# Moving the mask of the second query tile's row-maximum scores from a TensorE matmul to a fused VectorE add-and-reduce

A Trainium2 kernel in raw Bass, reviewed for correctness before it was run.

## The reference

~~~python
import numpy as np
import jax
import jax.numpy as jnp
def _softmax(x, axis=-1):
    return jax.nn.softmax(x, axis=axis)
def _gelu(x):
    return jax.nn.gelu(x, approximate=True)
def _silu(x):
    return jax.nn.silu(x)
def _sigmoid(x):
    return jax.nn.sigmoid(x)
def _layernorm(x, axis=-1, eps=1e-05):
    m = jnp.mean(x, axis=axis, keepdims=True)
    v = jnp.var(x, axis=axis, keepdims=True)
    return (x - m) / jnp.sqrt(v + eps)
def _scatter_add(tgt, idx, src, axis=0):
    return tgt.at[idx].add(src)
def _segment_sum(src, seg, n):
    return jax.ops.segment_sum(src, seg, n)
kernel_name = 'mk_decoder_postln_d1_seqx_r4_727fcc'
def setup_inputs(seed: int=0):
    np.random.seed(seed)
    _w = jnp.asarray
    def _rec_inputs():
        import jax
        import jax.numpy as jnp
        _rk = jax.random.key(seed)
        x = -0.0002928 + 1 * jax.random.normal(jax.random.fold_in(_rk, 1), (8, 256, 256), jnp.float32)
        _lenS = 256 - jax.random.randint(jax.random.fold_in(_rk, 7), (8,), 0, max(1, 256 // 4) + 1, jnp.int32)
        _lenS2 = 256 - jax.random.randint(jax.random.fold_in(_rk, 8), (8,), 0, max(1, 256 // 4) + 1, jnp.int32)
        _ctx_1024P = jax.random.normal(jax.random.fold_in(_rk, 11), (8, 16, 256), jnp.float32)
        _ctx_1024c = jax.random.dirichlet(jax.random.fold_in(_rk, 511), 0.3 * jnp.ones((16,), jnp.float32), (8, 256))
        _ctx_1024t = jnp.einsum('bsk,bkd->bsd', _ctx_1024c, _ctx_1024P)
        _ctx_1024t = _ctx_1024t * jax.lax.rsqrt(jnp.mean(jnp.square(_ctx_1024t)) + 1e-12) * 0.953939
        ctx_1024 = -1.39393e-06 + 0.999914 * (_ctx_1024t + 0.3 * jax.random.normal(jax.random.fold_in(_rk, 611), (8, 256, 256), jnp.float32))
        return (x, ctx_1024)
    x, ctx_1024 = _rec_inputs()
    def _L0_attn_setup():
        import jax, jax.numpy as jnp
        import numpy as np
        B, T, D = (2, 512, 256)
        H, W = (16, 64)
        HD = D // H
        key = jax.random.key(seed)
        ks = jax.random.split(key, 5)
        s = 0.02
        return {'x': jax.random.normal(ks[0], (B, T, D), dtype=jnp.float32), 'Wqkv': jax.random.normal(ks[1], (3 * D, D), dtype=jnp.float32) * s, 'bqkv': jax.random.normal(ks[2], (3 * D,), dtype=jnp.float32) * s, 'Wo': jax.random.normal(ks[3], (D, D), dtype=jnp.float32) * s, 'bo': jax.random.normal(ks[4], (D,), dtype=jnp.float32) * s}
    _L0_attn_all = _L0_attn_setup()
    _L0_attn_in = {k: v for k, v in _L0_attn_all.items() if k in ('Wqkv', 'bqkv', 'Wo', 'bo')}
    del _L0_attn_all
    def _L0_xattn_setup():
        import jax, jax.numpy as jnp
        import numpy as np
        NUM_HEADS = 16
        EMBED = 256
        ATTN = 256
        HEAD_DIM = ATTN // NUM_HEADS
        NEG = -2.0 ** 32 + 1.0
        LN_EPS = 1e-05
        def _layer_norm(x, gamma, beta):
            mu = jnp.mean(x, axis=-1, keepdims=True)
            var = jnp.mean(jnp.square(x - mu), axis=-1, keepdims=True)
            return (x - mu) * jax.lax.rsqrt(var + LN_EPS) * gamma + beta
        key = jax.random.key(seed)
        ks = jax.random.split(key, 12)
        B, S = (2, 512)
        scale_in = 1.0 / np.sqrt(EMBED)
        return {'query': jax.random.normal(ks[0], (B, S, EMBED), jnp.float32), 'key': jax.random.normal(ks[1], (B, S, EMBED), jnp.float32), 'value': jax.random.normal(ks[2], (B, S, EMBED), jnp.float32), 'Wq': jax.random.normal(ks[3], (EMBED, ATTN), jnp.float32) * scale_in, 'bq': jnp.zeros((ATTN,), jnp.float32), 'Wk': jax.random.normal(ks[4], (EMBED, ATTN), jnp.float32) * scale_in, 'bk': jnp.zeros((ATTN,), jnp.float32), 'Wv': jax.random.normal(ks[5], (EMBED, ATTN), jnp.float32) * scale_in, 'bv': jnp.zeros((ATTN,), jnp.float32), 'gamma': jnp.ones((ATTN,), jnp.float32), 'beta': jnp.zeros((ATTN,), jnp.float32)}
    _L0_xattn_all = _L0_xattn_setup()
    _L0_xattn_in = {k: v for k, v in _L0_xattn_all.items() if k in ('Wq', 'bq', 'Wk', 'bk', 'Wv', 'bv', 'gamma', 'beta')}
    del _L0_xattn_all
    def _L0_ffn_setup():
        import jax, jax.numpy as jnp
        import numpy as np
        NUM_GROUPS = 2
        EXPERT_CAPACITY = 160
        NUM_SELECTED = 2
        key = jax.random.key(seed)
        k1, k2, k3, k4 = jax.random.split(key, 4)
        B, S, H, E, F = (4, 512, 256, 8, 1024)
        return {'input_emb': jax.random.normal(k1, (B, S, H), dtype=jnp.float32), 'w_router': jax.random.normal(k2, (H, E), dtype=jnp.float32) * 0.02, 'wi': jax.random.normal(k3, (E, H, F), dtype=jnp.float32) * 0.02, 'wo': jax.random.normal(k4, (E, F, H), dtype=jnp.float32) * 0.02}
    _L0_ffn_all = _L0_ffn_setup()
    _L0_ffn_in = {k: v for k, v in _L0_ffn_all.items() if k in ('w_router', 'wi', 'wo')}
    del _L0_ffn_all
    return {'x': x, 'ctx_1024': ctx_1024, 'L0_attn_Wqkv': _L0_attn_in['Wqkv'], 'L0_attn_bqkv': _L0_attn_in['bqkv'], 'L0_attn_Wo': _L0_attn_in['Wo'], 'L0_attn_bo': _L0_attn_in['bo'], 'L0_xattn_Wq': _L0_xattn_in['Wq'], 'L0_xattn_bq': _L0_xattn_in['bq'], 'L0_xattn_Wk': _L0_xattn_in['Wk'], 'L0_xattn_bk': _L0_xattn_in['bk'], 'L0_xattn_Wv': _L0_xattn_in['Wv'], 'L0_xattn_bv': _L0_xattn_in['bv'], 'L0_xattn_gamma': _L0_xattn_in['gamma'], 'L0_xattn_beta': _L0_xattn_in['beta'], 'L0_ffn_w_router': _L0_ffn_in['w_router'], 'L0_ffn_wi': _L0_ffn_in['wi'], 'L0_ffn_wo': _L0_ffn_in['wo']}
def reference(x, ctx_1024, L0_attn_Wqkv, L0_attn_bqkv, L0_attn_Wo, L0_attn_bo, L0_xattn_Wq, L0_xattn_bq, L0_xattn_Wk, L0_xattn_bk, L0_xattn_Wv, L0_xattn_bv, L0_xattn_gamma, L0_xattn_beta, L0_ffn_w_router, L0_ffn_wi, L0_ffn_wo):
    import jax
    import jax.numpy as jnp
    def _L0_attn_ref(x, Wqkv, bqkv, Wo, bo):
        import jax, jax.numpy as jnp
        import numpy as np
        B, T, D = (2, 512, 256)
        H, W = (16, 64)
        HD = D // H
        b, t, d = x.shape
        qkv = x @ Wqkv.T + bqkv
        qkv = qkv.reshape(b, t, 3, H, HD)
        q = jnp.transpose(qkv[:, :, 0], (0, 2, 1, 3))
        k = jnp.transpose(qkv[:, :, 1], (0, 2, 1, 3))
        v = jnp.transpose(qkv[:, :, 2], (0, 2, 1, 3))
        scores = jnp.einsum('bhid,bhjd->bhij', q, k) / jnp.sqrt(jnp.float32(HD))
        i = jnp.arange(t)[:, None]
        j = jnp.arange(t)[None, :]
        mask = (j <= i) & (j >= i - (W - 1))
        scores = jnp.where(mask, scores, -jnp.inf)
        probs = jax.nn.softmax(scores, axis=-1)
        y = jnp.einsum('bhij,bhjd->bhid', probs, v)
        y = jnp.transpose(y, (0, 2, 1, 3)).reshape(b, t, d)
        return y @ Wo.T + bo
    def _L0_xattn_ref(query, key, value, Wq, bq, Wk, bk, Wv, bv, gamma, beta):
        import jax, jax.numpy as jnp
        import numpy as np
        NUM_HEADS = 16
        EMBED = 256
        ATTN = 256
        HEAD_DIM = ATTN // NUM_HEADS
        NEG = -2.0 ** 32 + 1.0
        LN_EPS = 1e-05
        def _layer_norm(x, gamma, beta):
            mu = jnp.mean(x, axis=-1, keepdims=True)
            var = jnp.mean(jnp.square(x - mu), axis=-1, keepdims=True)
            return (x - mu) * jax.lax.rsqrt(var + LN_EPS) * gamma + beta
        B, S, _ = query.shape
        H, D = (NUM_HEADS, HEAD_DIM)
        q = jax.nn.relu(query @ Wq + bq)
        k = jax.nn.relu(key @ Wk + bk)
        v = jax.nn.relu(value @ Wv + bv)
        qh = q.reshape(B, S, H, D)
        kh = k.reshape(B, S, H, D)
        vh = v.reshape(B, S, H, D)
        scores = jnp.einsum('bqhd,bkhd->bhqk', qh, kh) / jnp.sqrt(jnp.float32(D))
        causal = jnp.tril(jnp.ones((S, S), jnp.bool_))
        scores = jnp.where(causal[None, None], scores, jnp.float32(NEG))
        probs = jax.nn.softmax(scores, axis=-1)
        out = jnp.einsum('bhqk,bkhd->bqhd', probs, vh).reshape(B, S, H * D)
        out = out + q
        return _layer_norm(out, gamma, beta)
    def _L0_ffn_ref(input_emb, w_router, wi, wo):
        import jax, jax.numpy as jnp
        import numpy as np
        NUM_GROUPS = 2
        EXPERT_CAPACITY = 160
        NUM_SELECTED = 2
        B, S, H = input_emb.shape
        E = w_router.shape[1]
        G = NUM_GROUPS
        T = B * S // G
        C = EXPERT_CAPACITY
        K = NUM_SELECTED
        x = input_emb.reshape(G, T, H)
        router_logits = jnp.einsum('gth,he->gte', x.astype(jnp.float32), w_router.astype(jnp.float32))
        router_probs = jax.nn.softmax(router_logits, axis=-1)
        gate, idx = jax.lax.top_k(router_probs, K)
        mask = jax.nn.one_hot(idx, E, dtype=jnp.float32)
        mask_kt = jnp.swapaxes(mask, 1, 2).reshape(G, K * T, E)
        pos = jnp.cumsum(mask_kt, axis=1) * mask_kt - 1.0
        pos = jnp.swapaxes(pos.reshape(G, K, T, E), 1, 2)
        disp_k = jax.nn.one_hot(pos, C, dtype=jnp.float32) * mask[..., None]
        dispatch = disp_k.sum(axis=2)
        combine = jnp.einsum('gtk,gtkec->gtec', gate, disp_k)
        expert_in = jnp.einsum('gtec,gth->egch', dispatch, x)
        h = jax.nn.relu(jnp.einsum('egch,ehf->egcf', expert_in, wi))
        expert_out = jnp.einsum('egcf,efh->egch', h, wo)
        y = jnp.einsum('gtec,egch->gth', combine, expert_out)
        return y.reshape(B, S, H)
    x = _layernorm(x + _L0_attn_ref(x, L0_attn_Wqkv, L0_attn_bqkv, L0_attn_Wo, L0_attn_bo), axis=-1)
    x = _layernorm(x + _L0_xattn_ref(x, ctx_1024, ctx_1024, L0_xattn_Wq, L0_xattn_bq, L0_xattn_Wk, L0_xattn_bk, L0_xattn_Wv, L0_xattn_bv, L0_xattn_gamma, L0_xattn_beta), axis=-1)
    x = _layernorm(x + _L0_ffn_ref(x, L0_ffn_w_router, L0_ffn_wi, L0_ffn_wo), axis=-1)
    return x
_drawn_inputs = setup_inputs
def setup_inputs(seed=0):
    import zlib
    import numpy as np
    out = dict(_drawn_inputs(seed))
    spreads = {'L0_xattn_bq': (0.0, 0.1),
     'L0_xattn_bk': (0.0, 2.0),
     'L0_xattn_bv': (0.0, 0.1),
     'L0_xattn_gamma': (1.0, 0.2),
     'L0_xattn_beta': (0.0, 0.1)}
    factors = {'L0_attn_bqkv': 5.039}
    for name, (base, spread) in spreads.items():
        noise = np.random.default_rng([zlib.crc32(name.encode()), seed]).standard_normal(out[name].shape)
        drawn = base * np.exp(spread * noise) if base else spread * noise
        out[name] = jnp.asarray(drawn.astype(out[name].dtype))
    for name, factor in factors.items():
        out[name] = (out[name] * factor).astype(out[name].dtype)
    return out
~~~

## The kernel before

This version passed the check below.

Parts that the change does not touch are left out, as marked.

~~~python
from contextlib import ExitStack
import concourse.bass as bass
from concourse import mybir
F32 = mybir.dt.float32
BF16 = mybir.dt.bfloat16
U32 = mybir.dt.uint32
ALU = mybir.AluOpType
ACT = mybir.ActivationFunctionType
AX = mybir.AxisListType.X
P = 128
B, T, D = 8, 256, 256
H, HD, WIN = 16, 16, 64
C = D // P
HC = H // C
QT = T // P
NT = B * QT
G = H // 4
Q_SLOTS = (0, 1, 0, 1, 2, 0)
K_SLOTS = (0, 0, 1, 1, 0, 2)
SIDE = len(Q_SLOTS) * 16
KR = 6 * HD
MR = 3
KEYS0 = {"s": 192, "c": 256}
JOBS = 3 * G
E, TOPK, CAP, F = 8, 2, 160, 1024
GROUPS = 2
GB = B // GROUPS
GT = NT // GROUPS
FC = F // P
REST = CAP - P
ZW = 2 * D // 8
NG = E * TOPK * GT
ROW = D + 4
TOKENS = NT * P
NO_TOKEN = 1e9
ID, GATE, ID4 = D, D + 1, D + 2
BAD = 4096.0
NEG = -3.0e38
EPS = 1e-5
UNITS = [("s", 0), ("s", 1), ("s", 2), ("s", 3), ("c", 0), ("s", 4), ("c", 1), ("s", 5), ("c", 2), ("s", 6), ("c", 3), ("s", 7),
         ("c", 4), ("c", 5), ("c", 6), ("c", 7)]
UNIT_OF = {u: k for k, u in enumerate(UNITS)}
PAIRS = 4
TOK = 3
X1S = 4
WSLOTS = 4
XES = 5
X_SLOT = (0, 1, 2, 3, 0, 1, 2, 0)
X_TURN = (1, 1, 1, 1, 2, 2, 2, 3)
X_BEFORE = {4: 0, 5: 1, 6: 2, 7: 4}
LOADS = ((-20, 0), (-17.3, 1), (-16, 2), (-5, 3), (-4, 4), (2, 5), (6, 6), (14, 7), (22, 8), (26, 9))
PASSES = [(e, 0) for e in range(E)] + [(e, 1) for e in reversed(range(E))]
def first_slot(k):
    return JOBS * k + (2 if k >= 4 else 0)
def in_order():
# ... lines 56 to 58 left out
    for k, (layer, b) in enumerate(UNITS):
# ... lines 60 to 69 left out
        else:
# ... lines 71 to 73 left out
            for at, name in ((-19, "KC"), (-18, "CK"), (late - 11.5, "XC"), (late - 10.2, "QC"), (late - 9.2, "SC"), (late - 6, "XA"), (10, "VC"),
                             (33.3, "FQ"), (34.4, "R1"), (35.2, "L1"), (37, "R2"), (37.7, "L2")):
                add(n0 + at, name, k)
            for at, name in ((38.4, "XS"), (38.5, "XR"), (40, "RT")) if b == B - 1 else ((39.4, "XS"), (39.5, "XR"), (40.9, "RT")):
                add(n0 + at, name, k)
        for j in range(JOBS):
            add(n0 + j, "N", k, j)
# ... lines 81 to 86 left out
        add(n0 + 32.9, "YB", k)
    for at, i in LOADS:
        add(at, "LD", i)
    for n in range(GROUPS):
        end = first_slot(UNIT_OF[("c", (n + 1) * GB - 1)]) + 41
        for at, name in ((0, "GA"), (1, "GP"), (2, "GC"), (3, "GD")):
            add(end + at, name, n)
        for i in range(TOPK * GT):
            add(end + 3.1 + 0.75 * i, "GS", n, i)
# ... lines 96 to 112 left out
    for c in range(GB):
        add(begin[E] + 4.2 + 0.1 * c, "FL", 0, c)
        for at, name in ((2.6, "FM"), (2.8, "FR"), (4.5, "FF"), (4.6, "FN"), (4.9, "FS")):
            add(begin[E + 1 + c] + at, name, 0, c)
        add(begin[-1] + 1.6 + 0.01 * c, "FL", 1, c)
        for at, name in ((0, "FM"), (0.1, "FR"), (1.3, "FF"), (1.4, "FN"), (1.5, "FS")):
            add(begin[-1] + 2 + c + at, name, 1, c)
    return [seg[2:] for seg in sorted(plan)]
PLAN = in_order()
WORK_SEGS = ("QS", "KS", "VS", "KC", "XC", "QC", "VC", "FQ", "XR", "RT", "MT", "YA", "YB", "Y2", "WO", "GP", "XT", "H0", "H1", "H2", "EY")
WB = 3
WORK_TURN = {seg[0:2]: (i % WB, i // WB) for i, seg in enumerate(seg for seg in PLAN if seg[0] in WORK_SEGS)}
def weights_of(i):
    e = i if i < E else 2 * WSLOTS + 3 - i
    return e, e % WSLOTS
def weight_turn(e, n):
    return 1 if e < WSLOTS and n == 0 else 2 if e >= WSLOTS else 3
def attention_and_experts(nc: bass.Bass, a, out):
    with ExitStack() as ctx:
        def sb(name, shape, dt=F32):
            return ctx.enter_context(nc.sbuf_tensor(name, shape, dt))
        def sem(name):
            return ctx.enter_context(nc.semaphore(name))
        def sems(name, n):
            return [sem(f"{name}{i}") for i in range(n)]
        work = [ctx.enter_context(nc.psum_tensor(f"work{i}", [P, 512], F32)) for i in range(WB)]
        nat = [ctx.enter_context(nc.psum_tensor(f"nat{i}", [P, 512], F32)) for i in range(2)]
        byk = [ctx.enter_context(nc.psum_tensor(f"byk{i}", [P, 512], F32)) for i in range(2)]
        pv = ctx.enter_context(nc.psum_tensor("pv", [P, 512], F32))
        ident = sb("ident", [P, P])
        identb = sb("identb", [P, P], BF16)
        causal_q = sb("causal_q", [P, 1, P], BF16)
        window_q = sb("window_q", [P, 1, P], BF16)
        window_q1 = sb("window_q1", [P, 1, 192], BF16)
        causal_k = sb("causal_k", [P, 1, P], BF16)
        window_k0 = sb("window_k0", [P, 1, 192], BF16)
        window_k1 = sb("window_k1", [P, 1, P], BF16)
        mq0 = {"s": window_q, "c": causal_q}
        mq1 = {"s": window_q1, "c": causal_q}
        mk0 = {"s": window_k0, "c": causal_k}
        mk1 = {"s": window_k1, "c": causal_k}
        ws = sb("ws", [P, C, 3 * D])
        woT = sb("woT", [P, C, D])
        wc = {n: sb(f"w{n}_c", [P, C, D]) for n in "qkv"}
        bias = sb("bias", [P, 4 * C])
        rows = sb("rows", [P, 5, D])
        bv = {"s": rows[:, 0, :], "c": rows[:, 1, :]}
        bo, gamma, beta = (rows[:, i, :] for i in (2, 3, 4))
        wr = sb("wr", [P, C, 8])
        xres = sb("xres", [P, NT, ROW])
        xT = sb("xT", [P, TOK, C, T])
        cT = sb("cT", [P, TOK, C, T])
        fq = sb("fq", [P, X1S, C, T])
        fk = sb("fk", [P, C, T])
        resq = sb("resq", [P, C, T])
        res_sk = sb("res_sk", [P, C, T])
        resk = sb("resk", [P, C, T])
        parts = {k: sb(f"parts_{k}", [P, 2, 3, C, T], BF16) for k in "qk"}
        PAIR_U = H * T
        arena = sb("arena", [P, PAIRS * PAIR_U])
        stack = {}
        for i in range(PAIRS):
            for n, side in enumerate("qk"):
                at = i * PAIR_U + n * PAIR_U // 2
                stack[side, i] = arena[:, at:at + PAIR_U // 2].bitcast(BF16).rearrange("p (h t) -> p h t", h=H)
        vone = {layer: sb(f"v_{layer}", [P, 2, QT, H, 32]) for layer in "sc"}
        negm = sb("negm", [P, 2, QT, H])
        rm = sb("rm", [P, QT, H])
        mp = sb("mp", [P, 2, QT, P], BF16)
# ... lines 182 to 218 left out
        def flat(tile, names):
            return tile[tuple([slice(None)] * len(tile.shape))].rearrange(f"p {names} -> p ({names})")
        no_rows = flat(fq, "s c t")[:, X1S * C * T - 4 * ROW:]
        wi, wo = [], []
        for i in range(WSLOTS):
            at = i * PAIR_U
            wi.append(arena[:, at:at + C * F].rearrange("p (c n) -> p c n", c=C))
            wo.append(arena[:, at + C * F:at + PAIR_U].rearrange("p (c n) -> p c n", c=FC))
        hT = [flat(xT, "s c t")[:, 0:FC * CAP].rearrange("p (f t) -> p f t", f=FC), flat(ws, "c n")[:, 0:FC * CAP].rearrange("p (f t) -> p f t", f=FC)]
        xe = [flat(vone["s"], "s t h d")[:, i * 2 * ROW:(i + 1) * 2 * ROW].rearrange("p (t d) -> p t d", t=2) for i in range(3)]
# ... lines 229 to 235 left out
        x_dram = nc.dram_tensor("expert_x", [E * GROUPS * CAP, ROW], F32).ap()
        y_dram = nc.dram_tensor("token_y", [TOKENS + P + P // 4, D], F32).ap()
# ... lines 238 to 289 left out
        def _(sp):
# ... lines 291 to 311 left out
            def side_k(k, n, layer, b):
                stack_side("k", k)
                if k < PAIRS:
                    if k == 0:
                        sp.wait_ge(pool_cols, 1)
                    sp.dma_start(stack["k", k][KR:KR + MR, :, :].rearrange("p h t -> p (h t)").rearrange("p (a b) -> p a b", b=P),
                                 onesb[0:MR, :].unsqueeze(1).broadcast_to([MR, H * T // P, P])).then_inc(ones_in[k], 16)
            def MT(k, n, layer, b):
                emptied(sp, "MT", k)
# ... lines 321 to 323 left out
            def EL(x, _, layer, b):
# ... lines 325 to 338 left out
                sp.dma_start(xe[x % XES][:, 0, :], x_dram[row:row + P, :]).then_inc(xe_in[x % XES], 16)
                sp.dma_start(xe[x % XES][:, 1, :], x_dram[row + P:row + CAP, :].unsqueeze(0).broadcast_to([P // REST, REST, ROW]))\
                    .then_inc(xe_in[x % XES], 16)
            out_v = out.rearrange("b (t p) d -> p (b t) d", p=P)
# ... lines 343 to 357 left out
            sp.wait_ge(out_stored, 16 * B)
        @block.tensor
        def _(pe):
            def work_job(name, k, emit):
# ... lines 362 to 364 left out
            def transposes(bank, srcs):
                for i, src in enumerate(srcs):
                    last = nc.tensor.transpose(bank[:, i * P:(i + 1) * P], src, ident[:, :])
                return last
            def by_feature(bank, w, m0, tokens):
                for m in range(C):
                    for c in range(C):
                        last = nc.tensor.matmul(bank[:, m * T:(m + 1) * T], w[:, c, m0 + m * P:m0 + (m + 1) * P], tokens[:, c, :],
                                                start=(c == 0), stop=(c == C - 1))
                return last
            def by_token(bank, w, n0, tokens):
                for t in range(QT):
                    for c in range(C):
                        last = nc.tensor.matmul(bank[:, t * D:(t + 1) * D], tokens[:, c, t * P:(t + 1) * P], w[:, c, n0:n0 + D],
                                                start=(c == 0), stop=(c == C - 1))
                return last
            def QS(k, n, layer, b):
                if b == 0:
                    pe.wait_ge(ws_in, 16)
                pe.wait_ge(x_in[X_SLOT[b]], 16 * X_TURN[b])
                work_job("QS", k, lambda bank: by_feature(bank, ws, 0, x_T(b)))
            def KS(k, n, layer, b):
                work_job("KS", k, lambda bank: by_feature(bank, ws, D, x_T(b)))
            def VS(k, n, layer, b):
                if b == 0:
                    pe.wait_ge(w_s_v_in, 16)
                work_job("VS", k, lambda bank: by_token(bank, ws, 2 * D, x_T(b)))
            def KC(k, n, layer, b):
                if b == 0:
                    pe.wait_ge(wc_in["k"], 16)
                pe.wait_ge(c_in[b % TOK], 16 * (b // TOK + 1))
                work_job("KC", k, lambda bank: by_feature(bank, wc["k"], 0, cT[:, b % TOK, :, :]))
            def VC(k, n, layer, b):
                if b == 0:
                    pe.wait_ge(wc_in["v"], 16)
                work_job("VC", k, lambda bank: by_token(bank, wc["v"], 0, cT[:, b % TOK, :, :]))
            def XC(k, n, layer, b):
                pe.wait_ge(x1_ready, b + 1)
                work_job("XC", k, lambda bank: transposes(
                    bank, [x1[:, b % X1S, t, c * P:(c + 1) * P] for c in range(C) for t in range(QT)]))
            def QC(k, n, layer, b):
                if b == 0:
                    pe.wait_ge(wc_in["q"], 16)
                emptied(pe, "XC", k)
                work_job("QC", k, lambda bank: by_feature(bank, wc["q"], 0, x1_T))
            def bank_scores(bank, mask, heads, w, at, emit_pair):
                mw = mask.shape[2]
                nc.tensor.matmul(bank[:, 0:heads * w].rearrange("p (h t) -> p h t", t=w)[:, :, at:at + mw], identb[:, :],
                                 mask[:, :, :].broadcast_to([P, heads, mw]), start=True, stop=False, skip_group_check=True)
                for i in range(heads):
                    lhsT, rhs = emit_pair(i)
                    last = nc.tensor.matmul(bank[:, i * w:(i + 1) * w], lhsT, rhs, start=False, stop=(i == heads - 1), skip_group_check=True)
                return last
            def N(k, j, layer, b):
                q, ks = stack["q", k % PAIRS], stack["k", k % PAIRS]
                if j == 0:
                    if k == 0:
                        pe.wait_ge(masks_ready, 1)
                    pe.wait_ge(stacked["q"][k % PAIRS], SIDE * (k // PAIRS + 1))
                    pe.wait_ge(stacked["k"][k % PAIRS], SIDE * (k // PAIRS + 1))
                job = JOBS * k + j
                wait(pe, nat_free[job % 2], job // 2)
                g, i = divmod(j, 3)
                bank = nat[job % 2]
                if i == 0:
                    h0 = 4 * g
                    last = bank_scores(bank, mq0[layer], 4, P, 0, lambda h: (q[0:KR, h0 + h, 0:P], ks[0:KR, h0 + h, 0:P]))
                else:
                    h0, w = 4 * g + 2 * (i - 1), KEYS0[layer]
                    last = bank_scores(bank, mq1[layer], 2, w, w - mq1[layer].shape[2],
                                       lambda h: (q[0:KR, h0 + h, P:T], ks[0:KR, h0 + h, T - w:T]))
                last.then_inc(nat_full[job % 2], 1)
            def MT(k, n, layer, b):
                pe.wait_ge(mp_ready, k + 1)
                def emit(bank):
                    o = bank[:, :].bitcast(BF16)
                    for t in range(QT):
                        last = nc.tensor.transpose(o[:, t * P:(t + 1) * P], mp[:, k % 2, t, :], identb[:, :])
                    return last
                work_job("MT", k, emit)
            def T_(k, j, layer, b):
                q, ks = stack["q", k % PAIRS], stack["k", k % PAIRS]
                if j == 0:
                    pe.wait_ge(m_rows[k % 2], 16 * MR * (k // 2 + 1))
                    if k < PAIRS:
                        pe.wait_ge(ones_in[k], 16)
                job = JOBS * k + j
                wait(pe, exp_ready, job - 1)
                g, i = divmod(j, 3)
                bank = byk[job % 2]
                if i < 2:
                    h0, w = 4 * g + 2 * i, KEYS0[layer]
                    last = bank_scores(bank, mk0[layer], 2, w, 0, lambda h: (ks[0:KR + MR, h0 + h, 0:P], q[0:KR + MR, h0 + h, 0:w]))
                else:
                    h0 = 4 * g
                    last = bank_scores(bank, mk1[layer], 4, P, 0, lambda h: (ks[0:KR + MR, h0 + h, P:T], q[0:KR + MR, h0 + h, P:T]))
                last.then_inc(byk_full[job % 2], 1)
            def PV(k, g, layer, b):
                pe.wait_ge(exp_ready, JOBS * k + 3 * g + 3)
# ... lines 464 to 471 left out
                for kt in range(QT):
                    for j in range(4):
                        cols, src = ((0, KEYS0[layer]), (0, KEYS0[layer])) if kt == 0 else ((P, T), (256, 384))
                        last = nc.tensor.matmul(pv[32 * j:32 * j + 32, o + cols[0]:o + cols[1]], vone[layer][:, b % 2, kt, 4 * g + j, :],
                                                probs[:, g % 2, j, src[0]:src[1]], start=(kt == 0), stop=(kt == QT - 1),
                                                skip_group_check=True)
                last.then_inc(pv_full, 1)
            def Y1(name, t):
                def handle(k, n, layer, b):
# ... lines 481 to 499 left out
            def RT(k, n, layer, b):
# ... lines 501 to 503 left out
                def emit(bank):
                    for t in range(QT):
                        for c in range(C):
                            last = nc.tensor.matmul(bank[:, t * 8:(t + 1) * 8], x2_T[:, c, t * P:(t + 1) * P], wr[:, c, :],
                                                    start=(c == 0), stop=(c == C - 1))
                    return last
                work_job("RT", k, emit)
            def GP(n, _, layer, b):
# ... lines 512 to 560 left out
        def _(act):
            nc.scalar.preload_act_table_set("natural_log_exp_and_others")
            def two(bank):
                return bank[:, :].rearrange("p (a b) -> p a b", a=2)
            def biased(dst, name, k, first, func):
                bank = computed(act, name, k)
                for m in range(C):
# ... lines 568 to 588 left out
            def KC(k, n, layer, b):
# ... lines 590 to 593 left out
                biased(fk[:, :, :], "KC", k, 3 * C, ACT.Relu).then_inc(released("KC", k), 1)
            def copy_out(name, dst, prior=None):
                def handle(k, n, layer, b):
                    bank = computed(act, name, k)
                    if prior is not None and b > 0:
                        computed(act, prior, UNIT_OF[layer, b - 1])
                    nc.scalar.activation(dst[:, :, :], two(bank), ACT.Copy).then_inc(released(name, k), 1)
                return handle
            def MT(k, n, layer, b):
# ... lines 603 to 605 left out
            def T_(k, j, layer, b):
# ... lines 607 to 609 left out
                if i == 0:
                    wait(act, pv_full, G * k + g - 1)
                act.wait_ge(byk_full[job % 2], job // 2 + 1)
                bank = byk[job % 2]
                if i < 2:
                    dst, src = probs[:, g % 2, 2 * i:2 * i + 2, 0:n0], bank[:, 0:2 * n0].rearrange("p (a b) -> p a b", a=2)
                else:
                    dst, src = probs[:, g % 2, :, 256:384], bank[:, :].rearrange("p (a b) -> p a b", a=4)
                nc.scalar.activation(dst, src, ACT.Exp, scale=0.25).then_inc(exp_ready, 1)
            def PV(k, g, layer, b):
                if g % 2 == 0:
# ... lines 621 to 626 left out
            def rstd_of(norm, number, y, variance, log):
# ... lines 628 to 631 left out
                act.wait_ge(lnv_ready[norm], number + 1)
                nc.scalar.activation(y, log, ACT.Exp, scale=-0.5).then_inc(rstd_ready[norm], 1)
            def R1(k, n, layer, b):
                rstd_of("c", 2 * b, rstd["c"][:, :], mv["c"][:, :, 1], lnv["c"][:, :])
# ... lines 636 to 674 left out
            def clear(k, n, layer, b):
                if b == 0:
                    act.wait_ge(zeros_ready, 1)
                    nc.scalar.dma_start(x_dram.rearrange("(p n a) d -> p n (a d)", p=P, a=4),
                                        no_rows.unsqueeze(1).broadcast_to([P, E * GROUPS * CAP // P // 4, 4 * ROW])).then_inc(cleared, 16)
            def XT(x, _, layer, b):
                bank = computed(act, "XT", x)
# ... lines 682 to 698 left out
            def FN(n, c, layer, _):
                b = n * GB + c
                act.wait_ge(shift_ready, b + 1)
                for t in range(b * QT, (b + 1) * QT):
                    last = nc.scalar.activation(xres[:, t, 0:D], xres[:, t, 0:D], ACT.Identity, bias=last_shift[:, t:t + 1],
                                                scale=last_rstd[:, t:t + 1])
                last.then_inc(out_ready, 1)
            walk({"QS": QS, "KS": KS, "KC": KC, "QC": QC, "XC": copy_out("XC", x1_T), "Y2": copy_out("Y2", yn_T, "WO"),
                  "XR": copy_out("XR", x2_T, "RT"), "MT": MT, "T": T_, "PV": PV, "R1": R1, "R2": R2, "R3": R3, "GC": GC, "XB": clear, "LD": LD, "WL": WL,
                  "XT": XT, "H0": hidden("H0", range(0, 3)), "H2": hidden("H2", range(6, 8)), "FR": FR, "FN": FN})
        @block.vector
        def _(dve):
            V = nc.vector
# ... lines 712 to 739 left out
            def SC(k, n, layer, b):
                dve.wait_ge(part0["q"], k + 1)
                emptied(dve, "QC", k)
                wait(dve, split["q"], k)
                p = [parts["q"][:, k % 2, i, :, :] for i in range(3)]
                link(V.tensor_tensor(resq[:, :, :], fq[:, b % X1S, :, :], p[0], ALU.subtract))
                link(V.tensor_copy(p[1], resq[:, :, :]))
                V.tensor_tensor(p[2], resq[:, :, :], p[1], ALU.subtract).then_inc(split["q"], 1)
            def v_out(name, k, layer, b):
                if b == 0:
                    dve.wait_ge(rows_in, 16)
                if b >= 2:
                    dve.wait_ge(pv_full, G * UNIT_OF[layer, b - 2] + G)
                bank = computed(dve, name, k)
                return V.tensor_tensor(vone[layer][:, b % 2, :, :, 0:HD], bank[:, :].rearrange("p (t h d) -> p t h d", t=QT, h=H),
                                       bv[layer].unsqueeze(1).broadcast_to([P, QT, D]).rearrange("p t (h d) -> p t h d", h=H), ALU.add)
            def VS(k, n, layer, b):
                v_out("VS", k, layer, b).then_inc(released("VS", k), 1)
            def VC(k, n, layer, b):
                v_out("VC", k, layer, b).then_inc(released("VC", k), 1)
            def N(k, j, layer, b):
                job = JOBS * k + j
                g, i = divmod(j, 3)
                bank = nat[job % 2]
                dve.wait_ge(nat_full[job % 2], job // 2 + 1)
                if i == 0:
                    dst, src = negm[:, k % 2, 0, 4 * g:4 * g + 4], bank[:, :].rearrange("p (h k) -> p h k", h=4)
                else:
                    w = KEYS0[layer]
                    dst = negm[:, k % 2, 1, 4 * g + 2 * i - 2:4 * g + 2 * i]
                    src = bank[:, 0:2 * w].rearrange("p (h k) -> p h k", h=2)
                V.tensor_reduce(dst, src, AX, ALU.max, negate=True).then_inc(nat_free[job % 2], 1)
            def MP(k, n, layer, b):
                for i in range(2):
                    dve.wait_ge(nat_free[i], JOBS // 2 * (k + 1))
                if k >= 2:
                    computed(dve, "MT", k - 2)
                m, p = negm[:, k % 2, :, :], [mp[:, k % 2, :, i * H:(i + 1) * H] for i in range(3)]
                link(V.tensor_copy(p[0], m))
                link(V.tensor_tensor(rm[:, :, :], m, p[0], ALU.subtract))
                link(V.tensor_copy(p[1], rm[:, :, :]))
                V.tensor_tensor(p[2], rm[:, :, :], p[1], ALU.subtract).then_inc(mp_ready, 1)
            def moments(layer):
                for t in range(QT):
                    i = V.bn_stats(stats[layer][:, t, :], r[layer][:, t, :])
                link(i)
                for t in range(QT):
                    i = V.bn_aggr(mv[layer][:, t, :], stats[layer][:, t, :])
                i.then_inc(var_ready[layer], 1)
            def newton_step(y, variance, tmp):
                link(V.tensor_tensor(tmp, y, y, ALU.mult))
                link(V.scalar_tensor_tensor(out=tmp, in0=variance, scalar=EPS, in1=tmp, op0=ALU.add, op1=ALU.mult))
                link(V.tensor_scalar(tmp, tmp, -0.5, 1.5, ALU.mult, ALU.add))
                link(V.tensor_tensor(y, y, tmp, ALU.mult))
            def refine(layer, number):
                dve.wait_ge(rstd_ready[layer], number + 1)
                newton_step(rstd[layer][:, :], mv[layer][:, :, 1], newton[:, :])
            def Y1(name, t):
                def handle(k, n, layer, b):
                    bank = computed(dve, name, k)
                    if layer == "s" and b > 0:
                        computed(dve, "Y2", UNIT_OF["s", b - 1])
                    y = bank[:, :].rearrange("p (h d) -> p h d", h=H)
                    link(V.reciprocal(rec[:, t, :], y[:, :, HD]))
                    i = V.tensor_tensor(ynat[layer][:, t, :].rearrange("p (h d) -> p h d", h=H), y[:, :, 0:HD],
                                        rec[:, t, :].unsqueeze(2).broadcast_to([P, H, HD]), ALU.mult)
                    i.then_inc(released(name, k), 1)
                    if layer == "s" and t == QT - 1:
                        emptied(dve, "YA", k)
                        emptied(dve, "YB", k)
# ... lines 810 to 881 left out
            def GC(n, _, layer, b):
# ... lines 883 to 889 left out
                link(V.tensor_tensor(before[:, :], before[:, :], choice[:, n, :], ALU.mult))
                link(V.tensor_reduce(pos[:, n, :], before[:, :].rearrange("p (e kt) -> p kt e", e=E), AX, ALU.add))
                V.tensor_scalar(late[:, n, :], pos[:, n, :], float(CAP), BAD, ALU.is_gt, ALU.mult)
                link(V.tensor_tensor(slot[:, n, :], slot[:, n, :], pos[:, n, :], ALU.add))
                link(V.tensor_tensor(slot[:, n, :], slot[:, n, :], late[:, n, :], ALU.add))
                V.tensor_copy(put[:, n * TOPK * GT:(n + 1) * TOPK * GT], slot[:, n, :]).then_inc(routed, 1)
            def GD(n, _, layer, b):
                tiles = slice(n * GT, (n + 1) * GT)
                dve.wait_ge(expd_ready, n + 1)
                link(V.tensor_reduce(esum[:, tiles], expd[:, tiles, :], AX, ALU.add))
                link(V.reciprocal(esum[:, tiles], esum[:, tiles]))
                V.tensor_tensor(gates[:, tiles, :], expd[:, tiles, 0:TOPK], esum[:, tiles].unsqueeze(2).broadcast_to([P, GT, TOPK]), ALU.mult)\
                    .then_inc(gates_ready, 1)
            def H1(x, _, layer, b):
                bank = computed(dve, "H1", x)
                if x >= 2:
                    computed(dve, "EY", x - 2)
                V.tensor_scalar(hT[x % 2][:, 3:6, :], bank[:, 0:3 * CAP].rearrange("p (f t) -> p f t", f=3), 0.0, None, ALU.max)\
                    .then_inc(released("H1", x), 1)
            def EY(x, _, layer, b):
# ... lines 910 to 913 left out
                if x == 0:
                    dve.wait_ge(pool_cols, 1)
                V.tensor_scalar(target[:, x % 2, 0:1], x_e[:, 0, ID:ID + 1], spare[:, 0:1], None, ALU.min)
                V.tensor_scalar(target[:, x % 2, 1:2], x_e[:, 1, ID4:ID4 + 1], quarter[:, :], spare[:, 1:2], ALU.add, ALU.min).then_inc(targets, 1)
                V.tensor_scalar(ye[x % 2][:, 1, 0:ZW], bank[:, D:D + ZW], x_e[:, 1, GATE:GATE + 1], None, ALU.mult)
                V.tensor_scalar(ye[x % 2][:, 0, :], bank[:, 0:D], x_e[:, 0, GATE:GATE + 1], None, ALU.mult).then_inc(released("EY", x), 1)
            def FM(n, c, layer, _):
                b = n * GB + c
# ... lines 922 to 925 left out
                link(i)
                for t in tiles:
                    i = V.bn_aggr(last_mv[:, t, :], last_stats[:, t, :])
                i.then_inc(var_ready["out"], 1)
            def FF(n, c, layer, _):
                b = n * GB + c
                dve.wait_ge(rstd_ready["out"], b + 1)
                tiles = slice(b * QT, (b + 1) * QT)
                newton_step(last_rstd[:, tiles], last_mv[:, tiles, 1], last_newton[:, tiles])
                V.scalar_tensor_tensor(out=last_shift[:, tiles], in0=last_mv[:, tiles, 0], scalar=-1.0, in1=last_rstd[:, tiles],
                                       op0=ALU.mult, op1=ALU.mult).then_inc(shift_ready, 1)
            walk({"LD": LD, "SQ": SQ, "SK": SK, "SC": SC, "VS": VS, "VC": VC, "N": N, "MP": MP, "YA": Y1("YA", 0), "YB": Y1("YB", 1),
                  "FQ": FQ, "L1": L1, "L2": L2, "WO": WO, "L3": L3, "RT": RT, "GA": GA, "GC": GC, "GD": GD,
                  "H1": H1, "EY": EY, "FM": FM, "FF": FF})
        @block.gpsimd
        def _(pool):
            g_ = nc.gpsimd
            seq = [0]
            def link(ins):
                seq[0] += 1
                ins.then_inc(pool_seq, 1)
                pool.wait_ge(pool_seq, seq[0])
            def keep(m, base, cm, step):
                return g_.affine_select(out=m[:, :, :], in_=m[:, :, :], compare_op=ALU.is_ge, fill=NEG, base=base,
                                        pattern=[[0, 1], [step, m.shape[2]]], channel_multiplier=cm)
            g_.memset(ident[:, :], 0.0)
            g_.memset(identb[:, :], 0.0)
            for m in (causal_q, window_q, window_q1, causal_k, window_k0, window_k1):
                last = g_.memset(m[:, :, :], 0.0)
            link(last)
            g_.affine_select(out=identb[:, :], in_=identb[:, :], compare_op=ALU.not_equal, fill=1.0, base=0,
                             pattern=[[-1, P]], channel_multiplier=1)
            g_.affine_select(out=ident[:, :], in_=ident[:, :], compare_op=ALU.not_equal, fill=1.0, base=0,
                             pattern=[[-1, P]], channel_multiplier=1).then_inc(ident_ready, 1)
            keep(causal_q, 0, 1, -1)
            keep(window_q, 0, 1, -1)
            keep(window_q1, P - WIN, 1, -1)
            keep(causal_k, 0, -1, 1)
            keep(window_k0, 0, -1, 1)
            link(keep(window_k1, 0, -1, 1))
            keep(window_q, WIN - 1, -1, 1)
            keep(window_q1, -1, -1, 1)
            keep(window_k0, WIN - 1, 1, -1)
            keep(window_k1, WIN - 1, 1, -1).then_inc(masks_ready, 1)
            g_.memset(no_rows, NO_TOKEN).then_inc(zeros_ready, 1)
            for j in range(P // REST):
                link(g_.memset(quarter[j * REST:(j + 1) * REST, :], float(j)))
            link(g_.iota(spare[:, 0:1], [[0, 1]], base=TOKENS, channel_multiplier=1, allow_small_or_imprecise_dtypes=True))
            link(g_.iota(spare[:, 1:2], [[0, 1]], base=4 * (TOKENS + P), channel_multiplier=1, allow_small_or_imprecise_dtypes=True))
            g_.memset(onesb[:, :], 1.0).then_inc(pool_cols, 1)
            g_.memset(tri[:, :], 1.0)
            g_.memset(goes_on[:, :], 1.0)
            for n in range(GROUPS):
                g_.memset(gbase[:, n, :], float(n * CAP - 1))
            link(g_.iota(iota_e[:, :], [[1, E]], base=0, channel_multiplier=0, allow_small_or_imprecise_dtypes=True))
            link(g_.memset(goes_on[:, :].rearrange("p (a b) -> p a b", b=TOPK * GT)[:, :, 0:1], 0.0))
            g_.affine_select(out=tri[:, :], in_=tri[:, :], compare_op=ALU.is_ge, fill=0.0, base=0,
                             pattern=[[1, P]], channel_multiplier=-1).then_inc(pool_consts, 1)
            link(g_.memset(xres[:, :, D:ROW], 0.0))
            g_.iota(xres[:, :, ID:ID + 1], [[P, NT], [0, 1]], base=0, channel_multiplier=1, allow_small_or_imprecise_dtypes=True)
            g_.iota(xres[:, :, ID4:ID4 + 1], [[4 * P, NT], [0, 1]], base=0, channel_multiplier=4, allow_small_or_imprecise_dtypes=True)\
                .then_inc(numbered, 1)
            def put_gates(tile, tiles, k):
                g_.tensor_copy(xres[:, tile:tile + tiles, GATE], gates[:, tile:tile + tiles, k]).then_inc(ids_ready, 1)
            def CK(k, n, layer, b):
# ... lines 991 to 997 left out
            def XB(k, n, layer, b):
# ... lines 999 to 1002 left out
                x_b = xres[:, b * QT:(b + 1) * QT, 0:D]
                g_.tensor_tensor(x_b, x_b, bo.unsqueeze(1).broadcast_to([P, QT, D]), ALU.add).then_inc(xb_ready, 1)
            def XA(k, n, layer, b):
                pool.wait_ge(x1_ready, b + 1)
                computed(pool, "XC", k)
                x1_b = x1[:, b % X1S, :, :]
                g_.tensor_tensor(x1_b, x1_b, beta.unsqueeze(1).broadcast_to([P, QT, D]), ALU.add).then_inc(x1b_ready, 1)
            def VC(k, n, layer, b):
                emptied(pool, "VC", k)
                v = vone["c"][:, b % 2, :, :, 0:HD]
                g_.tensor_scalar(v, v, 0.0, None, ALU.max).then_inc(v_ready, 1)
            def GS(n, i, layer, b):
                k, j = divmod(i, GT)
                half = j // (GT // 2)
                tile = n * GT + j
                if i == 0:
# ... lines 1019 to 1025 left out
                    pool.wait_ge(ids_ready, 3 * n + 1)
                if k == 1 and j % (GT // 2) == 0:
                    pool.wait_ge(put_done[0][half], GT // 2 * 16 * (n + 1))
                    put_gates(tile, GT // 2, 1)
                    pool.wait_ge(ids_ready, 3 * n + half + 2)
                col = n * (TOPK * GT) + i
                pool.indirect_dma_start(out=x_dram, out_offset=bass.IndirectOffsetOnAxis(ap=put[:, col:col + 1], axis=0),
                                        in_=xres[:, tile, :], in_offset=None, bounds_check=E * GROUPS * CAP - 1, oob_is_err=False)\
                    .then_inc(put_done[k][half], 16)
            def ES(x, _, layer, b):
# ... lines 1036 to 1041 left out
                pool.indirect_dma_start(out=y_dram, out_offset=bass.IndirectOffsetOnAxis(ap=target[:, x % 2, 0:1], axis=0),
                                        in_=ye[x % 2][:, 0, :], in_offset=None, compute_op=ALU.add).then_inc(y_stored[x % 2], 16)
                pool.indirect_dma_start(out=y_dram.rearrange("n (j d) -> (n j) d", j=4),
                                        out_offset=bass.IndirectOffsetOnAxis(ap=target[:, x % 2, 1:2], axis=0),
                                        in_=ye[x % 2][:, 1, 0:ZW], in_offset=None, compute_op=ALU.add).then_inc(y_stored[x % 2], 16)
            walk({"CK": CK, "XB": XB, "XA": XA, "VC": VC, "GS": GS, "ES": ES})
def by_partition(a):
# ... lines 1049 to 1075 left out
def kernel(**inputs):
# ... lines 1077 to 1081 left out
    for name, array in laid_out({name: np.asarray(array) for name, array in inputs.items()}).items():
        arrays[f"in_{name}"] = np.ascontiguousarray(array)
        a[name] = nc.dram_tensor(f"in_{name}", array.shape, mybir.dt.from_np(array.dtype), kind="ExternalInput").ap()
    out = nc.dram_tensor("out", [B, T, D], F32, kind="ExternalOutput").ap()
# ... lines 1086 to 1089 left out
~~~

## The change

The natural-order score banks for queries 128 to 255 only feed the row maximum, so their mask need not be accumulated in PSUM by an identity matmul. TensorE now writes the bare scores of two heads. VectorE adds a resident bf16 mask, negates and takes the running minimum in one `tensor_tensor_reduce` per head, leaving the negated row maximum in `negm`. A 256-wide `causal_q1` gives the cross-attention layer a mask of full key width, and `after_mask` takes the elementwise result that nobody reads. This removes one matmul from two of every three N jobs.

~~~diff
--- before.py
+++ after.py
@@ -147,9 +147,11 @@
         causal_k = sb("causal_k", [P, 1, P], BF16)
         window_k0 = sb("window_k0", [P, 1, 192], BF16)
         window_k1 = sb("window_k1", [P, 1, P], BF16)
         mq0 = {"s": window_q, "c": causal_q}
-        mq1 = {"s": window_q1, "c": causal_q}
+        causal_q1 = sb("causal_q1", [P, 1, 256], BF16)
+        after_mask = sb("after_mask", [P, 2, 2, 256], BF16)
+        mq1 = {"s": window_q1, "c": causal_q1}
         mk0 = {"s": window_k0, "c": causal_k}
         mk1 = {"s": window_k1, "c": causal_k}
         ws = sb("ws", [P, C, 3 * D])
         woT = sb("woT", [P, C, D])
@@ -407,14 +409,16 @@
                     pe.wait_ge(wc_in["q"], 16)
                 emptied(pe, "XC", k)
                 work_job("QC", k, lambda bank: by_feature(bank, wc["q"], 0, x1_T))
             def bank_scores(bank, mask, heads, w, at, emit_pair):
-                mw = mask.shape[2]
-                nc.tensor.matmul(bank[:, 0:heads * w].rearrange("p (h t) -> p h t", t=w)[:, :, at:at + mw], identb[:, :],
-                                 mask[:, :, :].broadcast_to([P, heads, mw]), start=True, stop=False, skip_group_check=True)
+                if mask is not None:
+                    mw = mask.shape[2]
+                    nc.tensor.matmul(bank[:, 0:heads * w].rearrange("p (h t) -> p h t", t=w)[:, :, at:at + mw], identb[:, :],
+                                     mask[:, :, :].broadcast_to([P, heads, mw]), start=True, stop=False, skip_group_check=True)
                 for i in range(heads):
                     lhsT, rhs = emit_pair(i)
-                    last = nc.tensor.matmul(bank[:, i * w:(i + 1) * w], lhsT, rhs, start=False, stop=(i == heads - 1), skip_group_check=True)
+                    last = nc.tensor.matmul(bank[:, i * w:(i + 1) * w], lhsT, rhs, start=(mask is None and i == 0), stop=(i == heads - 1),
+                                            skip_group_check=True)
                 return last
             def N(k, j, layer, b):
                 q, ks = stack["q", k % PAIRS], stack["k", k % PAIRS]
                 if j == 0:
@@ -430,9 +434,9 @@
                     h0 = 4 * g
                     last = bank_scores(bank, mq0[layer], 4, P, 0, lambda h: (q[0:KR, h0 + h, 0:P], ks[0:KR, h0 + h, 0:P]))
                 else:
                     h0, w = 4 * g + 2 * (i - 1), KEYS0[layer]
-                    last = bank_scores(bank, mq1[layer], 2, w, w - mq1[layer].shape[2],
+                    last = bank_scores(bank, None, 2, w, 0,
                                        lambda h: (q[0:KR, h0 + h, P:T], ks[0:KR, h0 + h, T - w:T]))
                 last.then_inc(nat_full[job % 2], 1)
             def MT(k, n, layer, b):
                 pe.wait_ge(mp_ready, k + 1)
@@ -763,13 +767,18 @@
                 bank = nat[job % 2]
                 dve.wait_ge(nat_full[job % 2], job // 2 + 1)
                 if i == 0:
                     dst, src = negm[:, k % 2, 0, 4 * g:4 * g + 4], bank[:, :].rearrange("p (h k) -> p h k", h=4)
+                    V.tensor_reduce(dst, src, AX, ALU.max, negate=True).then_inc(nat_free[job % 2], 1)
                 else:
                     w = KEYS0[layer]
-                    dst = negm[:, k % 2, 1, 4 * g + 2 * i - 2:4 * g + 2 * i]
-                    src = bank[:, 0:2 * w].rearrange("p (h k) -> p h k", h=2)
-                V.tensor_reduce(dst, src, AX, ALU.max, negate=True).then_inc(nat_free[job % 2], 1)
+                    if job == 1:
+                        dve.wait_ge(masks_ready, 1)
+                    for h in range(2):
+                        head = 4 * g + 2 * i - 2 + h
+                        last = V.tensor_tensor_reduce(out=after_mask[:, job % 2, h, 0:w], in0=bank[:, h * w:(h + 1) * w], in1=mq1[layer][:, 0, :], scale=-1.0,
+                                                      scalar=-NEG, op0=ALU.add, op1=ALU.min, accum_out=negm[:, k % 2, 1, head:head + 1])
+                    last.then_inc(nat_free[job % 2], 1)
             def MP(k, n, layer, b):
                 for i in range(2):
                     dve.wait_ge(nat_free[i], JOBS // 2 * (k + 1))
                 if k >= 2:
@@ -949,9 +958,9 @@
                 return g_.affine_select(out=m[:, :, :], in_=m[:, :, :], compare_op=ALU.is_ge, fill=NEG, base=base,
                                         pattern=[[0, 1], [step, m.shape[2]]], channel_multiplier=cm)
             g_.memset(ident[:, :], 0.0)
             g_.memset(identb[:, :], 0.0)
-            for m in (causal_q, window_q, window_q1, causal_k, window_k0, window_k1):
+            for m in (causal_q, window_q, window_q1, causal_q1, causal_k, window_k0, window_k1):
                 last = g_.memset(m[:, :, :], 0.0)
             link(last)
             g_.affine_select(out=identb[:, :], in_=identb[:, :], compare_op=ALU.not_equal, fill=1.0, base=0,
                              pattern=[[-1, P]], channel_multiplier=1)
@@ -959,8 +968,9 @@
                              pattern=[[-1, P]], channel_multiplier=1).then_inc(ident_ready, 1)
             keep(causal_q, 0, 1, -1)
             keep(window_q, 0, 1, -1)
             keep(window_q1, P - WIN, 1, -1)
+            keep(causal_q1, P, 1, -1)
             keep(causal_k, 0, -1, 1)
             keep(window_k0, 0, -1, 1)
             link(keep(window_k1, 0, -1, 1))
             keep(window_q, WIN - 1, -1, 1)
~~~

## The check

The check is the build for the chip, then a run in the instruction-level simulator with its race detector on. The run must end, and the outputs must be finite and agree with the reference within bounds. The ways it can end:

A. it passes
B. a data race: two accesses to the same memory (SBUF, PSUM or DRAM) that nothing orders, a PSUM bank conflict among them
C. a semaphore race: a wait that different increments can meet, or an increment or clear that is not ordered with a wait and can change what the wait sees
D. deadlock or hang: instructions wait on each other for ever, whether the build finds the cycle, the simulator stops, or the run times out
E. NaN or inf turns up in an output or on the way
F. wrong values: finite, but they differ from the reference by more than the check allows
G. a read of memory that was never written or still holds another tile's data, or an access out of bounds
H. the build refuses the kernel: no space, an operand or instruction that the hardware rules do not allow, or a check of the builder such as low-precision accumulation
I. the chip stops the program with an error

## The review, before the run

**PSUM bits with the mask matmul gone.** With `mask is None`, head 0 uses `start=(mask is None and i == 0)` on columns 0:w, and head 1 uses `start=False` on w:2w. The Trainium skill's PSUM page says a first matmul clears the bits of the whole 2 KiB bank on the quadrants it writes. All 128 output rows are written, so head 1 finds clear bits and overwrites.
- The passing version already relied on this. Its cross-attention mask wrote only columns 128:256 and 384:512, and the score matmuls then wrote 0:128 with `start=False`.
- 2w is 512 or 384, inside one bank. VectorE reads only `bank[:, h * w:(h + 1) * w]`, all of it written.

**nat banks.** VectorE now reads a bank with two instructions, and only the second carries `last.then_inc(nat_free[job % 2], 1)`. One engine completes in order, and the kernel uses the same form in `moments` and `EY`. There is still one increment per job, so `wait(pe, nat_free[job % 2], job // 2)` and MP's `JOBS // 2 * (k + 1)` still count correctly.

**after_mask.** It is written only by VectorE and never read, so write-after-write is the only hazard.
- Same-slot pairs are jobs 2→4, 5→7, 8→10 and 11→13.
- Job 4 waits for `nat_full[0]` at 3. TensorE issues that fill after `nat_free[0]` reaches 2, which needs job 2 to be complete.
- Job 7 needs `nat_full[1]` at 4, hence `nat_free[1]` at 3, hence job 5.
- JOBS is 12, so parity carries across units. The two heads use different rows of the slot.

**negm.** Each head writes its own column, `4 * g + 2 * i - 2 + h`, covering the same pair as before. MP waits for both `nat_free` semaphores. Its reads of `m` are linked, so the writes two units later are ordered.

**Masks.** `causal_q1` joins the memset list before `link(last)`. Its `keep` precedes the linked `window_k1` pass and the final `masks_ready` increment. VectorE waits for `masks_ready` at job 1, its first mask read. Pool reaches that increment without needing VectorE, so no cycle appears.
- `keep(causal_q1, P, 1, -1)` keeps 128 + p - col >= 0, so key <= query for query 128 + p.
- `window_q1` is unchanged. Its column c stands for key 64 + c, matching `T - w:T`.

**Shapes and dtypes.** in0 is [P, w] fp32 in PSUM, and in1 is [P, 192] or [P, 256] bf16 in SBUF, equal to w in each layer. The output is [P, w] bf16 in SBUF and the accumulator is fp32 [P, 1]. Only one input is in PSUM, and every operand starts at partition 0.

**Numerics.** Taking the instruction as `(in0 + in1) * scale` reduced by min from `scalar`, a masked element becomes about 3.004e38, which is finite in both fp32 and bf16. An open element becomes -score. Every row keeps its diagonal, so the minimum is the negated maximum. A small error in it would cancel, since it only shifts the softmax and the denominator comes from the same exponentials. If scale applied to in0 alone, every masked row would get about -3e38 and the softmax would collapse.

**Space.** The additions are 512 + 2048 bytes per partition. The visible tiles come to about 163 KB. With guesses for the hidden `probs`, `x1`, transposes and residuals, the total is about 204 KB, against roughly 213,000 usable bytes by the skill's SBUF page. It should fit, although the hidden lines prevent an exact count.

**Least trusted place.** The `tensor_tensor_reduce` call deserves the least trust: whether the build accepts add with min, a mixed fp32/bf16 input pair and a bf16 discard output, and whether scale applies after op0. The accumulator is fp32 and the reduction is a min, so a low-precision accumulation objection is unlikely.

A 75%, B 4%, C 1%, D 2%, E 3%, F 4%, G 1%, H 9%, I 1%

Forecast: A

## The result

The version passed the check. It also gave the right result on a Trainium2 chip.

## An earlier try

An earlier version of this change failed with a data race:

~~~text
RaceCondition: Single-core race (core 0)
WRITE(after_mask) without proper synchronization with prior op WRITE(after_mask) which is DVE instruction #22, but this WRITE is only synchronized with DVE instructions through #19.
Prior Instruction I-6037 : DVE TENSOR_TENSOR_REDUCE_ADD_MIN wait:S[masks_ready]>=1 out=[dt.bfloat16@after_mask_set:[[256, 128], [1, 192]], dt.float32@negm_set+16:[[64, 128], [1, 1]]] in=[dt.float32@nat1_set:[[512, 128], [1, 192]], dt.bfloat16@window_q1_set:[[192, 128], [1, 192]], 300000000000000000000000000000000000000, -1] isa_opcode=174 verify=True op_name=TENSOR_TENSOR_REDUCE_ADD_MIN rd1_en=True subdim=0 shape=CustomDveShape.TTSS imm2=0.0 row=1 perf_max=0 stateful=False 
Current Instruction I-6038 : DVE TENSOR_TENSOR_REDUCE_ADD_MIN out=[dt.bfloat16@after_mask_set:[[256, 128], [1, 192]], dt.float32@negm_set+17:[[64, 128], [1, 1]]] in=[dt.float32@nat1_set+192:[[512, 128], [1, 192]], dt.bfloat16@window_q1_set:[[192, 128], [1, 192]], 300000000000000000000000000000000000000, -1] isa_opcode=174 verify=True op_name=TENSOR_TENSOR_REDUCE_ADD_MIN rd1_en=True subdim=0 shape=CustomDveShape.TTSS imm2=0.0 row=1 perf_max=0 stateful=False 
~~~

From that version to this one:

~~~diff
--- before.py
+++ after.py
@@ -143,19 +143,19 @@
         identb = sb("identb", [P, P], BF16)
         causal_q = sb("causal_q", [P, 1, P], BF16)
         window_q = sb("window_q", [P, 1, P], BF16)
         window_q1 = sb("window_q1", [P, 1, 192], BF16)
         causal_k = sb("causal_k", [P, 1, P], BF16)
         window_k0 = sb("window_k0", [P, 1, 192], BF16)
         window_k1 = sb("window_k1", [P, 1, P], BF16)
         mq0 = {"s": window_q, "c": causal_q}
         causal_q1 = sb("causal_q1", [P, 1, 256], BF16)
-        after_mask = sb("after_mask", [P, 256], BF16)
+        after_mask = sb("after_mask", [P, 2, 2, 256], BF16)
         mq1 = {"s": window_q1, "c": causal_q1}
         mk0 = {"s": window_k0, "c": causal_k}
         mk1 = {"s": window_k1, "c": causal_k}
         ws = sb("ws", [P, C, 3 * D])
         woT = sb("woT", [P, C, D])
         wc = {n: sb(f"w{n}_c", [P, C, D]) for n in "qkv"}
         bias = sb("bias", [P, 4 * C])
         rows = sb("rows", [P, 5, D])
         bv = {"s": rows[:, 0, :], "c": rows[:, 1, :]}
@@ -769,19 +769,19 @@
                 if i == 0:
                     dst, src = negm[:, k % 2, 0, 4 * g:4 * g + 4], bank[:, :].rearrange("p (h k) -> p h k", h=4)
                     V.tensor_reduce(dst, src, AX, ALU.max, negate=True).then_inc(nat_free[job % 2], 1)
                 else:
                     w = KEYS0[layer]
                     if job == 1:
                         dve.wait_ge(masks_ready, 1)
                     for h in range(2):
                         head = 4 * g + 2 * i - 2 + h
-                        last = V.tensor_tensor_reduce(out=after_mask[:, 0:w], in0=bank[:, h * w:(h + 1) * w], in1=mq1[layer][:, 0, :], scale=-1.0,
+                        last = V.tensor_tensor_reduce(out=after_mask[:, job % 2, h, 0:w], in0=bank[:, h * w:(h + 1) * w], in1=mq1[layer][:, 0, :], scale=-1.0,
                                                       scalar=-NEG, op0=ALU.add, op1=ALU.min, accum_out=negm[:, k % 2, 1, head:head + 1])
                     last.then_inc(nat_free[job % 2], 1)
             def MP(k, n, layer, b):
                 for i in range(2):
                     dve.wait_ge(nat_free[i], JOBS // 2 * (k + 1))
                 if k >= 2:
                     computed(dve, "MT", k - 2)
                 m, p = negm[:, k % 2, :, :], [mp[:, k % 2, :, i * H:(i + 1) * H] for i in range(3)]
                 link(V.tensor_copy(p[0], m))
~~~

## Which parts matter

Each of these was run through the same check:

- the change without its part at lines 767 to 771 (from `else:`) of the kernel before: passed the check

## Why

**The discard tile decides it, and the earlier try shows this.** `after_mask` is never read, but it is written twice in each job with `i` above 0. In the earlier try both heads wrote `after_mask[:, 0:w]`. The detector refused the second write: "this WRITE is only synchronized with DVE instructions through #19", while the first was "DVE instruction #22". The outputs `negm_set+16` and `negm_set+17`, with `nat1_set` and `nat1_set+192`, are heads 0 and 1 of job 1 in the first unit: slot 0, second query tile. Sharing one queue did not count as order between two writes to the same bytes.

The passing version writes `after_mask[:, job % 2, h, 0:w]`, and the two indices do different work.
- `h` separates the two writes inside one job, which no semaphore separates.
- `job % 2` separates neighbouring jobs. Job 2 waits for `nat_full[0]` at 2. TensorE raises it after `nat_free[0]` reaches 1, which proves job 0 finished and says nothing of job 1. With `h` alone, jobs 1 and 2 would by this count meet in the same row (not run).

For two jobs of equal parity the bank handshake gives the order. Before filling job m, TensorE runs `wait(pe, nat_free[job % 2], job // 2)`, so every earlier job of that parity has finished. Job 4 needs `nat_free[0]` at 2, meaning jobs 0 and 2. Job 5 needs `nat_free[1]` at 2, meaning jobs 1 and 3.

**One increment per job.** In a job with `i` above 0 only `last.then_inc(nat_free[job % 2], 1)` signals, and an `i == 0` job signals once from its `tensor_reduce`, so twelve jobs still give six increments per bank and `JOBS // 2 * (k + 1)` in MP still holds. An increment on each head would let TensorE refill a bank too early (not run).

**Start flag.** Without the mask matmul, `start=(mask is None and i == 0)` clears the bank's bits once. Head 1 then overwrites its own columns. Left at `start=False` for both heads, the scores could add onto the previous job's data (not run).

**Masks.** The wait on `masks_ready` sits at job 1, the first VectorE mask read. TensorE also waits for `masks_ready` before N job 0, so `nat_full[1]` already implies it. Whether the explicit wait is needed was not run.

**Numbers.** A masked element becomes about 3e38, and an open one becomes the negated score. The minimum from seed `-NEG` is the negated masked maximum.

**What the part left out shows.** Restoring the old VectorE branch, while TensorE keeps the bare scores, also passed. This reads as one `tensor_reduce` per job, since a second one on the `i == 0` jobs would double their increments. The second query tile's row maximum is then taken over all `w` keys with no mask added and can only be too large. The real mask is still applied in T through `mk0` and `mk1`. The shift appears in every exponential and in the denominator `y[:, :, HD]`, so it cancels unless the exponentials underflow. On these inputs the result stayed within bounds.

So the TensorE half stands by itself, and the check does not need the VectorE mask add. The pass rules out gross errors such as a `negm` near -3e38 in every row. It does not prove that each element of `causal_q1`, or the exact masked maximum, is right.

## On a chip

The version gave the right result on a Trainium2 chip, so whether the instruction builds and runs there is not left open. The change to the bank's bits touches only scores that feed `negm`, so a right output does not settle those bits. Since the check passes without the VectorE mask (the run with that part left out), a right result from this kernel says little about how the chip computes the masked maximum itself. Nothing shown compares `negm` directly.

## The review in hindsight

The forecast was right, and the deciding step was the `after_mask` paragraph. It treated a tile that nobody reads as a write-after-write hazard, noted that "The two heads use different rows of the slot", and followed `nat_full` back to `nat_free` for equal parity. The earlier try failed at exactly that place.

There are two real flaws, neither of which changes the verdict. The list "Same-slot pairs are jobs 2→4, 5→7, 8→10 and 11→13" leaves out 1→5, 4→8, 7→11 and 10→14, which the same wait covers. The review also did not say why parity is needed on top of the head index, namely that job 2's wait on `nat_full[0]` does not cover job 1.

On numerics it said "A small error in it would cancel". The run with the VectorE part left out goes further: dropping the mask from the second query tile's row maximum still passed. The code allows for that, short of underflow, because T applies `mk0` and `mk1` itself. The place named as least trusted, the `tensor_tensor_reduce` call, was already accepted by the build in the earlier try, whose message prints the instruction.

## What to carry to other kernels

When a fused instruction needs an output that nobody reads, treat that discard tile as a real buffer: two writes to the same bytes on one engine still need an order or separate slots. The Trainium skill's page "VectorE: DVE Perf Modes" makes the related point that the pipeline flush between Vector instructions is no data fence. Give one slot to each write that no semaphore separates, and show which existing wait covers each reuse. When a value only shifts a softmax, a passing check is weak evidence for the value itself, so test it separately.
